# Softmax scale constant in a fused AdaLN, causal attention and mixture-of-experts kernel

A Trainium2 kernel in Tile, reviewed for correctness before it was run.

## The reference

~~~python
import numpy as np
import jax
import jax.numpy as jnp
def _softmax(x, axis=-1):
    return jax.nn.softmax(x, axis=axis)
def _gelu(x):
    return jax.nn.gelu(x, approximate=True)
def _silu(x):
    return jax.nn.silu(x)
def _sigmoid(x):
    return jax.nn.sigmoid(x)
def _layernorm(x, axis=-1, eps=1e-05):
    m = jnp.mean(x, axis=axis, keepdims=True)
    v = jnp.var(x, axis=axis, keepdims=True)
    return (x - m) / jnp.sqrt(v + eps)
def _scatter_add(tgt, idx, src, axis=0):
    return tgt.at[idx].add(src)
def _segment_sum(src, seg, n):
    return jax.ops.segment_sum(src, seg, n)
kernel_name = 'mk_adaln_d1_jaxref_r8_e7967e'
def setup_inputs(seed: int=0):
    np.random.seed(seed)
    _w = jnp.asarray
    def _L0_attn_setup():
        import jax, jax.numpy as jnp
        import numpy as np
        key = jax.random.key(seed)
        ks = jax.random.split(key, 5)
        B, S, D = (1, 512, 256)
        H, Dh = (16, 128)
        scale = 1.0 / np.sqrt(D).astype(np.float32)
        return {'x': jax.random.normal(ks[0], (B, S, D), dtype=jnp.float32), 'W_K': jax.random.normal(ks[1], (H, Dh, D), dtype=jnp.float32) * scale, 'W_Q': jax.random.normal(ks[2], (H, Dh, D), dtype=jnp.float32) * scale, 'W_V': jax.random.normal(ks[3], (H, Dh, D), dtype=jnp.float32) * scale, 'W_O': jax.random.normal(ks[4], (D, H * Dh), dtype=jnp.float32) * scale}
    _L0_attn_in = _L0_attn_setup()
    def _L0_ffn_setup():
        import jax, jax.numpy as jnp
        import numpy as np
        COST_LAMBDA = 1e-07
        HID = [128, 256, 384, 512, 128, 256, 384, 512]
        TOP_K = 2
        def _gelu(v):
            return jax.nn.gelu(v, approximate=False)
        def _forward(x, down_w, down_b, up_w, up_b, router_w, router_b, shared_w1, shared_b1, shared_w2, shared_b2, core_w, core_b, expert_params):
            E = len(expert_params)
            h = x @ down_w + down_b
            cost = jnp.array([w1.shape[0] * w1.shape[1] + w2.shape[0] * w2.shape[1] for w1, _, w2, _ in expert_params], jnp.float32)
            logits = x @ router_w + router_b - COST_LAMBDA * cost
            probs = jax.nn.softmax(logits, axis=-1)
            topv, topi = jax.lax.top_k(probs, TOP_K)
            gate = jax.nn.softmax(topv, axis=-1)
            out = jnp.zeros_like(h)
            for k in range(TOP_K):
                mask = jax.nn.one_hot(topi[..., k], E, dtype=h.dtype)
                acc = jnp.zeros_like(h)
                for e, (w1, b1, w2, b2) in enumerate(expert_params):
                    hm = h * mask[..., e:e + 1]
                    acc = acc + (_gelu(_gelu(hm) @ w1 + b1) @ w2 + b2)
                out = out + acc * gate[..., k:k + 1]
            out = out + 0.1 * (_gelu(_gelu(h) @ shared_w1 + shared_b1) @ shared_w2 + shared_b2)
            out = out @ up_w + up_b
            out = out + (_gelu(x) @ core_w + core_b)
            return out
        key = jax.random.key(seed)
        ks = iter(jax.random.split(key, 80))
        def W(shape):
            return jax.random.normal(next(ks), shape, jnp.float32) * 0.02
        B, T, D, L = (4, 256, 256, 128)
        inp = {'x': jax.random.normal(next(ks), (B, T, D), jnp.float32)}
        inp['down_w'] = W((D, L))
        inp['down_b'] = jnp.zeros((L,), jnp.float32)
        inp['up_w'] = W((L, D))
        inp['up_b'] = jnp.zeros((D,), jnp.float32)
        inp['router_w'] = W((D, len(HID)))
        inp['router_b'] = jnp.zeros((len(HID),), jnp.float32)
        inp['shared_w1'] = W((L, L))
        inp['shared_b1'] = jnp.zeros((L,), jnp.float32)
        inp['shared_w2'] = W((L, L))
        inp['shared_b2'] = jnp.zeros((L,), jnp.float32)
        inp['core_w'] = W((D, D))
        inp['core_b'] = jnp.zeros((D,), jnp.float32)
        for e, h in enumerate(HID):
            inp[f'e{e}_w1'] = W((L, h))
            inp[f'e{e}_b1'] = jnp.zeros((h,), jnp.float32)
            inp[f'e{e}_w2'] = W((h, L))
            inp[f'e{e}_b2'] = jnp.zeros((L,), jnp.float32)
        return inp
    _L0_ffn_in = _L0_ffn_setup()
    _L0_c = _w((lambda *s: np.random.randn(*s).astype(np.float32) * 0.05)(4, 256))
    _L0_wmod = _w((lambda *s: np.random.randn(*s).astype(np.float32) * 0.05)(256, 6 * 256) * 256 ** (-0.5))
    _d = {'L0_attn_x': _L0_attn_in['x'], 'L0_attn_W_K': _L0_attn_in['W_K'], 'L0_attn_W_Q': _L0_attn_in['W_Q'], 'L0_attn_W_V': _L0_attn_in['W_V'], 'L0_attn_W_O': _L0_attn_in['W_O'], 'L0_ffn_down_w': _L0_ffn_in['down_w'], 'L0_ffn_down_b': _L0_ffn_in['down_b'], 'L0_ffn_up_w': _L0_ffn_in['up_w'], 'L0_ffn_up_b': _L0_ffn_in['up_b'], 'L0_ffn_router_w': _L0_ffn_in['router_w'], 'L0_ffn_router_b': _L0_ffn_in['router_b'], 'L0_ffn_shared_w1': _L0_ffn_in['shared_w1'], 'L0_ffn_shared_b1': _L0_ffn_in['shared_b1'], 'L0_ffn_shared_w2': _L0_ffn_in['shared_w2'], 'L0_ffn_shared_b2': _L0_ffn_in['shared_b2'], 'L0_ffn_core_w': _L0_ffn_in['core_w'], 'L0_ffn_core_b': _L0_ffn_in['core_b'], 'L0_ffn_e0_w1': _L0_ffn_in['e0_w1'], 'L0_ffn_e0_b1': _L0_ffn_in['e0_b1'], 'L0_ffn_e0_w2': _L0_ffn_in['e0_w2'], 'L0_ffn_e0_b2': _L0_ffn_in['e0_b2'], 'L0_ffn_e1_w1': _L0_ffn_in['e1_w1'], 'L0_ffn_e1_b1': _L0_ffn_in['e1_b1'], 'L0_ffn_e1_w2': _L0_ffn_in['e1_w2'], 'L0_ffn_e1_b2': _L0_ffn_in['e1_b2'], 'L0_ffn_e2_w1': _L0_ffn_in['e2_w1'], 'L0_ffn_e2_b1': _L0_ffn_in['e2_b1'], 'L0_ffn_e2_w2': _L0_ffn_in['e2_w2'], 'L0_ffn_e2_b2': _L0_ffn_in['e2_b2'], 'L0_ffn_e3_w1': _L0_ffn_in['e3_w1'], 'L0_ffn_e3_b1': _L0_ffn_in['e3_b1'], 'L0_ffn_e3_w2': _L0_ffn_in['e3_w2'], 'L0_ffn_e3_b2': _L0_ffn_in['e3_b2'], 'L0_ffn_e4_w1': _L0_ffn_in['e4_w1'], 'L0_ffn_e4_b1': _L0_ffn_in['e4_b1'], 'L0_ffn_e4_w2': _L0_ffn_in['e4_w2'], 'L0_ffn_e4_b2': _L0_ffn_in['e4_b2'], 'L0_ffn_e5_w1': _L0_ffn_in['e5_w1'], 'L0_ffn_e5_b1': _L0_ffn_in['e5_b1'], 'L0_ffn_e5_w2': _L0_ffn_in['e5_w2'], 'L0_ffn_e5_b2': _L0_ffn_in['e5_b2'], 'L0_ffn_e6_w1': _L0_ffn_in['e6_w1'], 'L0_ffn_e6_b1': _L0_ffn_in['e6_b1'], 'L0_ffn_e6_w2': _L0_ffn_in['e6_w2'], 'L0_ffn_e6_b2': _L0_ffn_in['e6_b2'], 'L0_ffn_e7_w1': _L0_ffn_in['e7_w1'], 'L0_ffn_e7_b1': _L0_ffn_in['e7_b1'], 'L0_ffn_e7_w2': _L0_ffn_in['e7_w2'], 'L0_ffn_e7_b2': _L0_ffn_in['e7_b2'], 'L0_c': _L0_c, 'L0_wmod': _L0_wmod}
    _x0 = _d['L0_attn_x']
    _d['L0_attn_x'] = jax.random.normal(jax.random.fold_in(jax.random.key(seed), 1), (4, 512, 256), dtype=_x0.dtype)
    del _x0
    return _d
def reference(L0_attn_x, L0_attn_W_K, L0_attn_W_Q, L0_attn_W_V, L0_attn_W_O, L0_ffn_down_w, L0_ffn_down_b, L0_ffn_up_w, L0_ffn_up_b, L0_ffn_router_w, L0_ffn_router_b, L0_ffn_shared_w1, L0_ffn_shared_b1, L0_ffn_shared_w2, L0_ffn_shared_b2, L0_ffn_core_w, L0_ffn_core_b, L0_ffn_e0_w1, L0_ffn_e0_b1, L0_ffn_e0_w2, L0_ffn_e0_b2, L0_ffn_e1_w1, L0_ffn_e1_b1, L0_ffn_e1_w2, L0_ffn_e1_b2, L0_ffn_e2_w1, L0_ffn_e2_b1, L0_ffn_e2_w2, L0_ffn_e2_b2, L0_ffn_e3_w1, L0_ffn_e3_b1, L0_ffn_e3_w2, L0_ffn_e3_b2, L0_ffn_e4_w1, L0_ffn_e4_b1, L0_ffn_e4_w2, L0_ffn_e4_b2, L0_ffn_e5_w1, L0_ffn_e5_b1, L0_ffn_e5_w2, L0_ffn_e5_b2, L0_ffn_e6_w1, L0_ffn_e6_b1, L0_ffn_e6_w2, L0_ffn_e6_b2, L0_ffn_e7_w1, L0_ffn_e7_b1, L0_ffn_e7_w2, L0_ffn_e7_b2, L0_c, L0_wmod):
    def _L0_attn_ref(x, W_K, W_Q, W_V, W_O):
        import jax, jax.numpy as jnp
        import numpy as np
        b, pos, d_model = x.shape
        d_head = W_K.shape[1]
        k = jnp.einsum('ihd,bpd->biph', W_K, x)
        q = jnp.einsum('ihd,bpd->biph', W_Q, x)
        v = jnp.einsum('ihd,bpd->biph', W_V, x)
        scores = jnp.einsum('biph,biqh->biqp', k, q)
        mask = jnp.tril(jnp.ones((pos, pos), dtype=x.dtype))
        masked = scores * mask - jnp.float32(10000000000.0) * (1.0 - mask)
        attn = jax.nn.softmax(masked / jnp.sqrt(jnp.float32(d_head)), axis=-1)
        z = jnp.einsum('biqp,biph->biqh', attn, v)
        z_flat = jnp.transpose(z, (0, 2, 1, 3)).reshape(b, pos, -1)
        out = jnp.einsum('df,bqf->bqd', W_O, z_flat)
        return out
    def _L0_ffn_ref(x, down_w, down_b, up_w, up_b, router_w, router_b, shared_w1, shared_b1, shared_w2, shared_b2, core_w, core_b, e0_w1, e0_b1, e0_w2, e0_b2, e1_w1, e1_b1, e1_w2, e1_b2, e2_w1, e2_b1, e2_w2, e2_b2, e3_w1, e3_b1, e3_w2, e3_b2, e4_w1, e4_b1, e4_w2, e4_b2, e5_w1, e5_b1, e5_w2, e5_b2, e6_w1, e6_b1, e6_w2, e6_b2, e7_w1, e7_b1, e7_w2, e7_b2):
        import jax, jax.numpy as jnp
        import numpy as np
        COST_LAMBDA = 1e-07
        HID = [128, 256, 384, 512, 128, 256, 384, 512]
        TOP_K = 2
        def _gelu(v):
            return jax.nn.gelu(v, approximate=False)
        def _forward(x, down_w, down_b, up_w, up_b, router_w, router_b, shared_w1, shared_b1, shared_w2, shared_b2, core_w, core_b, expert_params):
            E = len(expert_params)
            h = x @ down_w + down_b
            cost = jnp.array([w1.shape[0] * w1.shape[1] + w2.shape[0] * w2.shape[1] for w1, _, w2, _ in expert_params], jnp.float32)
            logits = x @ router_w + router_b - COST_LAMBDA * cost
            probs = jax.nn.softmax(logits, axis=-1)
            topv, topi = jax.lax.top_k(probs, TOP_K)
            gate = jax.nn.softmax(topv, axis=-1)
            out = jnp.zeros_like(h)
            for k in range(TOP_K):
                mask = jax.nn.one_hot(topi[..., k], E, dtype=h.dtype)
                acc = jnp.zeros_like(h)
                for e, (w1, b1, w2, b2) in enumerate(expert_params):
                    hm = h * mask[..., e:e + 1]
                    acc = acc + (_gelu(_gelu(hm) @ w1 + b1) @ w2 + b2)
                out = out + acc * gate[..., k:k + 1]
            out = out + 0.1 * (_gelu(_gelu(h) @ shared_w1 + shared_b1) @ shared_w2 + shared_b2)
            out = out @ up_w + up_b
            out = out + (_gelu(x) @ core_w + core_b)
            return out
        ep = [(e0_w1, e0_b1, e0_w2, e0_b2), (e1_w1, e1_b1, e1_w2, e1_b2), (e2_w1, e2_b1, e2_w2, e2_b2), (e3_w1, e3_b1, e3_w2, e3_b2), (e4_w1, e4_b1, e4_w2, e4_b2), (e5_w1, e5_b1, e5_w2, e5_b2), (e6_w1, e6_b1, e6_w2, e6_b2), (e7_w1, e7_b1, e7_w2, e7_b2)]
        return _forward(x, down_w, down_b, up_w, up_b, router_w, router_b, shared_w1, shared_b1, shared_w2, shared_b2, core_w, core_b, ep)
    x = L0_attn_x
    mod = (_silu(L0_c) @ L0_wmod).reshape(L0_c.shape[0], 6, 1, -1)
    sa, ca, ga, sb, cb, gb = (mod[:, 0], mod[:, 1], mod[:, 2], mod[:, 3], mod[:, 4], mod[:, 5])
    ga = (2 * (ga >= 0) - 1) * jnp.maximum(jnp.abs(ga), 0.25)
    gb = (2 * (gb >= 0) - 1) * jnp.maximum(jnp.abs(gb), 0.25)
    h = _layernorm(x, axis=-1) * (1 + ca) + sa
    x = x + ga * _L0_attn_ref(h, L0_attn_W_K, L0_attn_W_Q, L0_attn_W_V, L0_attn_W_O)
    h = _layernorm(x, axis=-1) * (1 + cb) + sb
    x = x + gb * _L0_ffn_ref(h, L0_ffn_down_w, L0_ffn_down_b, L0_ffn_up_w, L0_ffn_up_b, L0_ffn_router_w, L0_ffn_router_b, L0_ffn_shared_w1, L0_ffn_shared_b1, L0_ffn_shared_w2, L0_ffn_shared_b2, L0_ffn_core_w, L0_ffn_core_b, L0_ffn_e0_w1, L0_ffn_e0_b1, L0_ffn_e0_w2, L0_ffn_e0_b2, L0_ffn_e1_w1, L0_ffn_e1_b1, L0_ffn_e1_w2, L0_ffn_e1_b2, L0_ffn_e2_w1, L0_ffn_e2_b1, L0_ffn_e2_w2, L0_ffn_e2_b2, L0_ffn_e3_w1, L0_ffn_e3_b1, L0_ffn_e3_w2, L0_ffn_e3_b2, L0_ffn_e4_w1, L0_ffn_e4_b1, L0_ffn_e4_w2, L0_ffn_e4_b2, L0_ffn_e5_w1, L0_ffn_e5_b1, L0_ffn_e5_w2, L0_ffn_e5_b2, L0_ffn_e6_w1, L0_ffn_e6_b1, L0_ffn_e6_w2, L0_ffn_e6_b2, L0_ffn_e7_w1, L0_ffn_e7_b1, L0_ffn_e7_w2, L0_ffn_e7_b2)
    return x
~~~

## The kernel before

This version gave wrong values:

~~~text
output 0 (4, 512, 256): relative error 4.023e-02 (under 2e-2 is asked for); farthest at (3, 477, 92): -0.19093510508537292 for 0.11070966720581055
~~~

~~~python
from contextlib import ExitStack
import numpy as np
import concourse.bass as bass
import concourse.tile as tile
from concourse import mybir
from concourse.bass import ts
from concourse.masks import make_causal_mask, make_identity
from concourse._compat import with_exitstack
F32 = mybir.dt.float32
AF = mybir.ActivationFunctionType
ALU = mybir.AluOpType
AX = mybir.AxisListType
PSUM = bass.MemoryType.PSUM
P = 128
B, S, D = 4, 512, 256
H, DH = 16, 128
NT = S // P
DC = D // P
HG = 4
NG = H // HG
L = 128
HID = (128, 256, 384, 512, 128, 256, 384, 512)
E = len(HID)
NCH = sum(HID) // P
COST_LAMBDA = 1e-07
LN_EPS = 1e-05
SCALE = 1.0 / 16.0
MASKED = -1e10 * SCALE
M_DOWN, M_UP, M_CORE, M_ROUTER = 0, DC * L, DC * L + D, DC * L + D + DC * D
M_END = M_ROUTER + DC * E
C_B1, C_B2, C_DOWN = 0, NCH + 1, NCH + 1 + E + 1
C_END = C_DOWN + 1
R_UP, R_CORE, R_ROUTER, R_COST, R_DESC = 0, D, 2 * D, 2 * D + E, 2 * D + 2 * E
R_END = R_DESC + E
@with_exitstack
def adaln_attention_moe_kernel(
    ctx: ExitStack,
    tc: tile.TileContext,
    x: bass.AP,
    wq: bass.AP,
    wk: bass.AP,
    wv: bass.AP,
    wo: bass.AP,
    w1: bass.AP,
    w2: bass.AP,
    mats: bass.AP,
    cols: bass.AP,
    rows: bass.AP,
    c_t: bass.AP,
    wmod: bass.AP,
    out: bass.AP,
):
    nc = tc.nc
    const = ctx.enter_context(tc.tile_pool(name="const", bufs=1))
    work = ctx.enter_context(tc.tile_pool(name="work", bufs=2))
    small = ctx.enter_context(tc.tile_pool(name="small", bufs=2))
    psum = ctx.enter_context(tc.tile_pool(name="psum", bufs=2, space=PSUM))
    cT = const.tile([P, DC, B], F32, tag="cT", name="cT")
    nc.scalar.dma_start(cT, c_t.rearrange("(c p) b -> p c b", p=P))
    wm = []
    for c in range(DC):
        wm.append(work.tile([P, 6 * D], F32, tag="v", name=f"wmod_{c}"))
        nc.scalar.dma_start(wm[c], wmod[ts(c, P), :])
    xs = []
    for b in range(B):
        xs.append(const.tile([P, NT, D], F32, tag=f"x{b}", name=f"x{b}"))
        nc.sync.dma_start(
            xs[b], x[b * S : (b + 1) * S, :].rearrange("(t p) d -> p t d", p=P)
        )
    wq_g, wk_g, wv_g, wo_g = [], [], [], []
    for g in range(NG):
        for held, src, nm in ((wv_g, wv, "wv"), (wq_g, wq, "wq"), (wk_g, wk, "wk")):
            t = const.tile([P, DC, HG * DH], F32, tag=f"{nm}{g}", name=f"{nm}{g}")
            nc.sync.dma_start(
                t, src[:, ts(g, HG * DH)].rearrange("(c p) n -> p c n", p=P)
            )
            held.append(t)
        t = const.tile([P, HG, D], F32, tag=f"wo{g}", name=f"wo{g}")
        nc.sync.dma_start(
            t, wo[ts(g, HG * DH), :].rearrange("(h p) d -> p h d", p=P)
        )
        wo_g.append(t)
    mt = const.tile([P, M_END], F32, tag="mats", name="mats")
    nc.gpsimd.dma_start(mt, mats)
    ct = const.tile([P, C_END], F32, tag="cols", name="cols")
    nc.gpsimd.dma_start(ct, cols)
    rt = const.tile([P, R_END], F32, tag="rows", name="rows")
    nc.gpsimd.dma_start(rt, rows.partition_broadcast(P))
    w1t = const.tile([P, NCH + 1, P], F32, tag="w1", name="w1")
    nc.gpsimd.dma_start(w1t, w1.rearrange("p (c n) -> p c n", n=P))
    w2t = const.tile([P, NCH + 1, L], F32, tag="w2", name="w2")
    nc.gpsimd.dma_start(w2t, w2.rearrange("p (c n) -> p c n", n=L))
    down_w = mt[:, M_DOWN:M_UP].rearrange("p (c n) -> p c n", n=L)
    up_w = mt[:, M_UP:M_CORE]
    core_w = mt[:, M_CORE:M_ROUTER].rearrange("p (c n) -> p c n", n=D)
    router_w = mt[:, M_ROUTER:M_END].rearrange("p (c n) -> p c n", n=E)
    b1 = ct[:, C_B1:C_B2]
    ident = const.tile([P, P], F32, tag="ident", name="ident")
    make_identity(nc, ident)
    mask = const.tile([P, P], F32, tag="mask", name="mask")
    make_causal_mask(nc, mask, mask_val=MASKED)
    sel = const.tile([E, E, P], F32, tag="sel", name="sel")
    nc.gpsimd.memset(sel, 0.0)
    nc.gpsimd.affine_select(
        out=sel,
        in_=sel,
        compare_op=ALU.not_equal,
        fill=1.0,
        base=0,
        pattern=[[-1, E], [0, P]],
        channel_multiplier=1,
    )
    sc_e = small.tile([P, DC, B], F32, tag="silu_e", name="sc_e")
    nc.scalar.activation(sc_e, cT, AF.Exp, scale=-1.0)
    sc_d = small.tile([P, DC, B], F32, tag="silu_d", name="sc_d")
    nc.vector.tensor_scalar(sc_d, sc_e, 1.0, None, ALU.add)
    sc_r = small.tile([P, DC, B], F32, tag="silu_r", name="sc_r")
    nc.vector.reciprocal(sc_r, sc_d)
    sc = small.tile([P, DC, B], F32, tag="silu", name="sc")
    nc.vector.tensor_mul(sc, cT, sc_r)
    modr = work.tile([B, 6 * D], F32, tag="attnT", name="modr", bufs=1)
    for n in range(3):
        pm = psum.tile([P, 512], F32, tag="pj", name=f"pm_{n}")
        for c in range(DC):
            nc.tensor.matmul(
                pm[:B, :],
                lhsT=sc[:, c, :],
                rhs=wm[c][:, ts(n, 512)],
                start=(c == 0),
                stop=(c == DC - 1),
            )
        nc.vector.tensor_copy(modr[:, ts(n, 512)], pm[:B, :])
    pt = psum.tile([P, 8, B], F32, tag="tr", name="pt_mod")
    firsts = [0, P, D, D + P, 3 * D, 3 * D + P, 4 * D, 4 * D + P]
    for i, f in enumerate(firsts):
        nc.tensor.transpose(pt[:, i, :], modr[:, f : f + P], ident[:B, :B])
    modT = const.tile([P, 8, B], F32, tag="modT", name="modT")
    for i in (0, 4):
        nc.vector.tensor_copy(modT[:, i : i + 2, :], pt[:, i : i + 2, :])
        nc.vector.tensor_scalar(
            modT[:, i + 2 : i + 4, :], pt[:, i + 2 : i + 4, :], 1.0, None, ALU.add
        )
    gates = const.tile([B, 2, D], F32, tag="gates", name="gates")
    for i, f in enumerate((2 * D, 5 * D)):
        g = modr[:, f : f + D]
        sgn = work.tile([B, D], F32, tag="gate0", name=f"g_sgn_{i}")
        nc.vector.tensor_scalar(sgn, g, 0.0, 2.0, ALU.is_ge, ALU.mult)
        mag = work.tile([B, D], F32, tag="gate1", name=f"g_mag_{i}")
        nc.vector.tensor_scalar(mag, g, -1.0, None, ALU.mult)
        nc.vector.scalar_tensor_tensor(mag, mag, 0.25, g, op0=ALU.max, op1=ALU.max)
        nc.vector.scalar_tensor_tensor(
            gates[:, i, :], sgn, 1.0, mag, op0=ALU.subtract, op1=ALU.mult
        )
    def gate_rows(b: int, which: int):
        pg = psum.tile([P, D], F32, tag="pj", name=f"pg_{b}_{which}")
        nc.tensor.matmul(
            pg, lhsT=sel[:B, b, :], rhs=gates[:, which, :], start=True, stop=True
        )
        t = work.tile([P, D], F32, tag=f"gate{which}", name=f"gate_{b}_{which}")
        nc.scalar.copy(t, pg)
        return t
    def norm_stats(b: int, which: int):
        st = small.tile([P, NT, 6], F32, tag="st", name=f"st_{b}_{which}")
        mv = small.tile([P, NT, 2], F32, tag=f"mv{which}", name=f"mv_{b}_{which}", bufs=4)
        for t in range(NT):
            nc.vector.bn_stats(st[:, t, :], xs[b][:, t, :])
            nc.vector.bn_aggr(mv[:, t, :], st[:, t, :])
        ve = small.tile([P, NT], F32, tag="ve", name=f"ve_{b}_{which}")
        nc.vector.tensor_scalar(ve, mv[:, :, 1], LN_EPS, None, ALU.add)
        sd = small.tile([P, NT], F32, tag="sd", name=f"sd_{b}_{which}")
        nc.scalar.activation(sd, ve, AF.Sqrt)
        r0 = small.tile([P, NT], F32, tag="r0", name=f"r0_{b}_{which}")
        nc.vector.reciprocal(r0, sd)
        nt = small.tile([P, NT], F32, tag="nt", name=f"nt_{b}_{which}")
        nc.vector.tensor_mul(nt, r0, r0)
        nc.vector.tensor_mul(nt, nt, ve)
        nc.vector.tensor_scalar(nt, nt, -0.5, 1.5, ALU.mult, ALU.add)
        rstd = small.tile([P, NT], F32, tag=f"rstd{which}", name=f"rstd_{b}_{which}", bufs=4)
        nc.vector.tensor_mul(rstd, r0, nt)
        return mv, rstd
    def normed(b: int, which: int, mv, rstd):
        xn = work.tile([P, NT, D], F32, tag="xn", name=f"xn_{b}_{which}", bufs=1)
        for t in range(NT):
            nc.vector.tensor_scalar(
                xn[:, t, :],
                xs[b][:, t, :],
                mv[:, t, 0:1],
                rstd[:, t : t + 1],
                ALU.subtract,
                ALU.mult,
            )
        return xn
    def modulated(b: int, which: int, xn):
        hT = work.tile([P, DC, S], F32, tag="hT", name=f"hT_{b}_{which}", bufs=5)
        for c in range(DC):
            ptr = psum.tile([P, S], F32, tag="tr", name=f"ptn_{b}_{which}_{c}")
            for t in range(NT):
                nc.tensor.transpose(ptr[:, ts(t, P)], xn[:, t, ts(c, P)], ident)
            nc.vector.tensor_scalar(
                hT[:, c, :],
                ptr,
                modT[:, 4 * which + 2 + c, b : b + 1],
                modT[:, 4 * which + c, b : b + 1],
                ALU.mult,
                ALU.add,
            )
        return hT
    stats1 = [norm_stats(b, 0) for b in range(B)]
    hTs: dict[int, bass.AP] = {}
    gate_a: dict[int, bass.AP] = {}
    vs: dict[tuple[int, int], bass.AP] = {}
    def start_batch(b: int):
        hTs[b] = modulated(b, 0, normed(b, 0, *stats1[b]))
        gate_a[b] = gate_rows(b, 0)
    def values(b: int, g: int):
        v = work.tile([P, NT, HG * DH], F32, tag="v", name=f"v_{b}_{g}")
        for t in range(NT):
            pv = psum.tile([P, HG * DH], F32, tag="pj", name=f"pv_{b}_{g}_{t}")
            for c in range(DC):
                nc.tensor.matmul(
                    pv,
                    lhsT=hTs[b][:, c, ts(t, P)],
                    rhs=wv_g[g][:, c, :],
                    start=(c == 0),
                    stop=(c == DC - 1),
                )
            if t % 2:
                nc.vector.tensor_copy(v[:, t, :], pv)
            else:
                nc.scalar.copy(v[:, t, :], pv)
        vs[b, g] = v
    def project(b: int, h: int):
        g, j = divmod(h, HG)
        got = []
        for nm, w, scale in (("q", wq_g, SCALE), ("k", wk_g, 1.0)):
            pp = psum.tile([P, S], F32, tag="pj", name=f"p{nm}_{b}_{h}")
            for c in range(DC):
                nc.tensor.matmul(
                    pp,
                    lhsT=w[g][:, c, ts(j, DH)],
                    rhs=hTs[b][:, c, :],
                    start=(c == 0),
                    stop=(c == DC - 1),
                )
            t = work.tile([P, S], F32, tag=f"{nm}T", name=f"{nm}T_{b}_{h}")
            nc.scalar.activation(t, pp, AF.Copy, scale=scale)
            got.append(t)
        return got
    def first_col(i: int) -> int:
        return P * i * (i + 1) // 2
    def weights(b: int, h: int, qT, kT):
        e = work.tile([P, first_col(NT)], F32, tag="e", name=f"e_{b}_{h}")
        for i in range(NT):
            n = (i + 1) * P
            ps = psum.tile([P, S], F32, tag="sc", name=f"ps_{b}_{h}_{i}", bufs=3)
            nc.tensor.matmul(
                ps[:, :n], lhsT=qT[:, ts(i, P)], rhs=kT[:, :n], start=True, stop=True
            )
            nc.vector.tensor_tensor(ps[:, ts(i, P)], ps[:, ts(i, P)], mask, ALU.add)
            nmax = small.tile([P, 1], F32, tag="nmax", name=f"nmax_{b}_{h}_{i}", bufs=4)
            nc.vector.tensor_reduce(nmax, ps[:, :n], AX.X, ALU.max, negate=True)
            ei = e[:, first_col(i) : first_col(i) + n]
            tot = small.tile([P, 1], F32, tag="tot", name=f"tot_{b}_{h}_{i}", bufs=4)
            nc.scalar.activation(ei, ps[:, :n], AF.Exp, bias=nmax, accum_out=tot)
            inv = small.tile([P, 1], F32, tag="inv", name=f"inv_{b}_{h}_{i}", bufs=4)
            nc.vector.reciprocal(inv, tot)
            nc.vector.tensor_scalar(ei, ei, inv, None, ALU.mult)
        return e
    def turned(b: int, h: int, e):
        aT = work.tile([P, NT, S], F32, tag="attnT", name=f"attnT_{b}_{h}", bufs=1)
        for i in range(NT):
            ptr = psum.tile([P, NT, P], F32, tag="tr", name=f"pta_{b}_{h}_{i}")
            for c in range(i + 1):
                nc.tensor.transpose(
                    ptr[:, c, :], e[:, first_col(i) + c * P : first_col(i) + (c + 1) * P], ident
                )
            nc.vector.tensor_copy(aT[:, : i + 1, ts(i, P)], ptr[:, : i + 1, :])
        return aT
    def mixed(b: int, h: int, aT):
        g, j = divmod(h, HG)
        pz = psum.tile([P, S], F32, tag="av", name=f"pz_{b}_{h}", bufs=1)
        for c in range(NT):
            nc.tensor.matmul(
                pz[:, c * P :],
                lhsT=vs[b, g][:, c, ts(j, DH)],
                rhs=aT[:, c, c * P :],
                start=(c == 0),
                stop=(c == NT - 1),
            )
        z = work.tile([P, S], F32, tag="z", name=f"z_{b}_{h}", bufs=6)
        nc.scalar.copy(z, pz)
        return z
    def pair(a: bass.AP) -> bass.AP:
        return a.unsqueeze(1).to_broadcast([P, 2, a.shape[-1]])
    def project_out(b: int, g: int, zs):
        for u in range(NT // 2):
            po = psum.tile([P, 2, D], F32, tag="pj", name=f"po_{b}_{g}_{u}")
            for t in range(2):
                for j in range(HG):
                    nc.tensor.matmul(
                        po[:, t, :],
                        lhsT=zs[j][:, ts(2 * u + t, P)],
                        rhs=wo_g[g][:, j, :],
                        start=(j == 0),
                        stop=(j == HG - 1),
                    )
            tmp = work.tile([P, 2, D], F32, tag="tmp", name=f"tmp_{b}_{g}_{u}")
            nc.vector.tensor_tensor(tmp, po, pair(gate_a[b]), ALU.mult)
            xu = xs[b][:, 2 * u : 2 * u + 2, :]
            nc.gpsimd.tensor_tensor(xu, xu, tmp, ALU.add)
    def each(a: bass.AP) -> bass.AP:
        return a.unsqueeze(2).to_broadcast([P, NT, E])
    def row(at: int) -> bass.AP:
        return rt[:, at : at + E].unsqueeze(1).to_broadcast([P, NT, E])
    def route(b: int, hT):
        def t3(nm):
            return small.tile([P, NT, E], F32, tag=f"r_{nm}", name=f"r_{nm}_{b}")
        def t2(nm):
            return small.tile([P, NT], F32, tag=f"r_{nm}", name=f"r_{nm}_{b}")
        pl = psum.tile([P, NT, E], F32, tag="pj", name=f"pl_{b}")
        for t in range(NT):
            for c in range(DC):
                nc.tensor.matmul(
                    pl[:, t, :],
                    lhsT=hT[:, c, ts(t, P)],
                    rhs=router_w[:, c, :],
                    start=(c == 0),
                    stop=(c == DC - 1),
                )
        lg, mx, sm = t3("lg"), t2("mx"), t2("sm")
        nc.vector.tensor_tensor(lg, pl, row(R_ROUTER), ALU.add)
        nc.vector.tensor_tensor(lg, lg, row(R_COST), ALU.subtract)
        nc.vector.tensor_reduce(mx, lg, AX.X, ALU.max)
        nc.vector.tensor_tensor(lg, lg, each(mx), ALU.subtract)
        nc.scalar.activation(lg, lg, AF.Exp)
        nc.vector.tensor_reduce(sm, lg, AX.X, ALU.add)
        nc.vector.reciprocal(sm, sm)
        nc.vector.tensor_tensor(lg, lg, each(sm), ALU.mult)
        def top(nm):
            m, s, first, hot = t2("m" + nm), t3("s" + nm), t2("f" + nm), t3("h" + nm)
            nc.vector.tensor_reduce(m, lg, AX.X, ALU.max)
            nc.vector.tensor_tensor(s, lg, each(m), ALU.is_equal)
            nc.vector.tensor_tensor(s, s, row(R_DESC), ALU.mult)
            nc.vector.tensor_reduce(first, s, AX.X, ALU.max)
            nc.vector.tensor_tensor(hot, s, each(first), ALU.is_equal)
            return m, hot
        m1, hot1 = top("1")
        nc.vector.scalar_tensor_tensor(lg, hot1, -2.0, lg, op0=ALU.mult, op1=ALU.add)
        m2, hot2 = top("2")
        g1, g2 = t2("g1"), t2("g2")
        nc.vector.tensor_tensor(g2, m2, m1, ALU.subtract)
        nc.scalar.activation(g2, g2, AF.Exp)
        nc.vector.tensor_scalar(g1, g2, 1.0, None, ALU.add)
        nc.vector.reciprocal(g1, g1)
        nc.vector.tensor_mul(g2, g2, g1)
        nc.vector.tensor_tensor(hot1, hot1, each(g1), ALU.mult)
        nc.vector.tensor_tensor(hot2, hot2, each(g2), ALU.mult)
        gt = small.tile([P, NT, E], F32, tag="r_gt", name=f"r_gt_{b}", bufs=B)
        nc.vector.tensor_tensor(gt, hot1, hot2, ALU.add)
        return gt
    h2Ts: dict[int, bass.AP] = {}
    routed: dict[int, bass.AP] = {}
    normed2: dict[int, bass.AP] = {}
    def after_attention(b: int):
        normed2[b] = normed(b, 1, *norm_stats(b, 1))
    def before_ffn(b: int):
        h2Ts[b] = modulated(b, 1, normed2[b])
        routed[b] = route(b, h2Ts[b])
    start_batch(0)
    order = [(b, h) for b in range(B) for h in range(H)]
    last = None
    group = []
    due = None
    for b, h in [*order, (B, 0)]:
        if b < B:
            if h % HG == 0:
                values(b, h // HG)
            qk = project(b, h)
        if last is not None:
            aT = turned(*last)
        if b < B:
            e = weights(b, h, *qk)
        if due is not None:
            before_ffn(due)
            due = None
        if last is not None:
            lb, lh, _ = last
            group.append(mixed(lb, lh, aT))
            if len(group) == HG:
                project_out(lb, lh // HG, group)
                group = []
            if lh == H - 1:
                after_attention(lb)
                due = lb
        if b < B:
            last = (b, h, e)
            if h == H // 2 and b + 1 < B:
                start_batch(b + 1)
    gb1 = const.tile([P, NCH], F32, tag="gb1", name="gb1")
    nc.scalar.activation(gb1, b1[:, :NCH], AF.Gelu)
    pc = psum.tile([P, 1], F32, tag="pj", name="pc")
    for c in range(NCH):
        nc.tensor.matmul(
            pc, lhsT=w2t[:, c, :], rhs=gb1[:, c : c + 1], start=(c == 0), stop=(c == NCH - 1)
        )
    b2s = small.tile([P, 1], F32, tag="b2s", name="b2s")
    nc.vector.tensor_reduce(b2s, ct[:, C_B2 : C_B2 + E], AX.X, ALU.add)
    nc.vector.scalar_tensor_tensor(
        b2s, ct[:, C_B2 + E : C_B2 + E + 1], 0.1, b2s, op0=ALU.mult, op1=ALU.add
    )
    cvec = const.tile([P, 1], F32, tag="cvec", name="cvec")
    nc.vector.tensor_tensor(cvec, pc, b2s, ALU.add)
    obias = const.tile([P, D], F32, tag="obias", name="obias")
    nc.vector.tensor_tensor(obias, rt[:, R_UP:R_CORE], rt[:, R_CORE:R_ROUTER], ALU.add)
    chunks = [(e, c) for e, n in enumerate(HID) for c in range(n // P)]
    def ffn(b: int):
        hT = h2Ts[b]
        pd = psum.tile([P, S], F32, tag="pj", name=f"pd_{b}")
        for c in range(DC):
            nc.tensor.matmul(
                pd, lhsT=down_w[:, c, :], rhs=hT[:, c, :], start=(c == 0), stop=(c == DC - 1)
            )
        gh = work.tile([P, S], F32, tag="qT", name=f"gh_{b}")
        nc.scalar.activation(gh, pd, AF.Gelu, bias=ct[:, C_DOWN : C_DOWN + 1])
        gx = work.tile([P, DC, S], F32, tag="v", name=f"gx_{b}")
        nc.scalar.activation(gx, hT, AF.Gelu)
        pgt = psum.tile([E, NT, P], F32, tag="tr", name=f"pgt_{b}")
        for t in range(NT):
            nc.tensor.transpose(pgt[:, t, :], routed[b][:, t, :], ident)
        gT = work.tile([E, S], F32, tag="z", name=f"gT_{b}", bufs=6)
        nc.vector.tensor_copy(gT, pgt.rearrange("e t p -> e (t p)"))
        acc = psum.tile([P, S], F32, tag="av", name=f"acc_{b}", bufs=1)
        def second(i, act):
            nc.tensor.matmul(acc, lhsT=w2t[:, i, :], rhs=act, start=(i == 0), stop=(i == NCH))
        spread, waiting = None, []
        for i in range(NCH + 1):
            if i < NCH and chunks[i][1] == 0:
                spread = psum.tile([P, S], F32, tag="tr", name=f"spread_{b}_{i}")
                nc.tensor.matmul(
                    spread, lhsT=sel[:, chunks[i][0], :], rhs=gT, start=True, stop=True
                )
            ph = psum.tile([P, S], F32, tag="sc", name=f"ph_{b}_{i}", bufs=3)
            nc.tensor.matmul(ph, lhsT=w1t[:, i, :], rhs=gh, start=True, stop=True)
            if len(waiting) == 2:
                second(*waiting.pop(0))
            hid = work.tile([P, S], F32, tag="kT", name=f"hid_{b}_{i}")
            nc.scalar.activation(hid, ph, AF.Gelu, bias=b1[:, i : i + 1])
            act = work.tile([P, S], F32, tag="z", name=f"act_{b}_{i}", bufs=6)
            if i < NCH:
                nc.vector.scalar_tensor_tensor(
                    act, hid, gb1[:, i : i + 1], spread, op0=ALU.subtract, op1=ALU.mult
                )
            else:
                nc.vector.tensor_scalar(act, hid, 0.1, None, ALU.mult)
            waiting.append((i, act))
        for w in waiting:
            second(*w)
        oT = work.tile([P, S], F32, tag="z", name=f"oT_{b}", bufs=6)
        nc.scalar.activation(oT, acc, AF.Identity, bias=cvec)
        gate_b = gate_rows(b, 1)
        for u in range(NT // 2):
            py = psum.tile([P, 2, D], F32, tag="pj", name=f"py_{b}_{u}")
            for t in range(2):
                tok = ts(2 * u + t, P)
                for c in range(DC):
                    nc.tensor.matmul(
                        py[:, t, :],
                        lhsT=gx[:, c, tok],
                        rhs=core_w[:, c, :],
                        start=(c == 0),
                        stop=False,
                    )
                nc.tensor.matmul(py[:, t, :], lhsT=oT[:, tok], rhs=up_w, start=False, stop=True)
            y = work.tile([P, 2, D], F32, tag="tmp", name=f"y_{b}_{u}")
            nc.vector.tensor_tensor(y, py, pair(obias), ALU.add)
            nc.vector.tensor_tensor(y, y, pair(gate_b), ALU.mult)
            nc.gpsimd.tensor_tensor(y, y, xs[b][:, 2 * u : 2 * u + 2, :], ALU.add)
            r0 = b * S + 2 * u * P
            nc.sync.dma_start(
                out[r0 : r0 + 2 * P, :].rearrange("(t p) d -> p t d", p=P), y
            )
    ffn(0)
    before_ffn(due)
    for b in range(1, B):
        ffn(b)
def kernel(**inputs):
    import concourse.bacc as _bacc
    from concourse.bass_utils import run_bass_kernel_spmd as _run
    a = {k.removeprefix("L0_"): np.asarray(v) for k, v in inputs.items()}
    def chunked(w):
        return w.reshape(-1, P, w.shape[1]).transpose(1, 0, 2).reshape(P, -1)
    firsts = [a[f"ffn_e{e}_w1"] for e in range(E)] + [a["ffn_shared_w1"]]
    seconds = [a[f"ffn_e{e}_w2"] for e in range(E)] + [a["ffn_shared_w2"]]
    b1s = [a[f"ffn_e{e}_b1"] for e in range(E)] + [a["ffn_shared_b1"]]
    b2s = [a[f"ffn_e{e}_b2"] for e in range(E)] + [a["ffn_shared_b2"]]
    cost = np.float32(COST_LAMBDA) * np.array([2 * L * h for h in HID], np.float32)
    packed = {
        "x": a["attn_x"].reshape(B * S, D),
        "wq": a["attn_W_Q"].reshape(H * DH, D).T,
        "wk": a["attn_W_K"].reshape(H * DH, D).T,
        "wv": a["attn_W_V"].reshape(H * DH, D).T,
        "wo": a["attn_W_O"].T,
        "w1": np.concatenate(firsts, axis=1),
        "w2": np.concatenate([chunked(w) for w in seconds], axis=1),
        "mats": np.concatenate(
            [
                chunked(a["ffn_down_w"]),
                a["ffn_up_w"],
                chunked(a["ffn_core_w"]),
                chunked(a["ffn_router_w"]),
            ],
            axis=1,
        ),
        "cols": np.concatenate(
            [np.concatenate(b1s).reshape(-1, P).T, np.stack(b2s, axis=1), a["ffn_down_b"][:, None]],
            axis=1,
        ),
        "rows": np.concatenate(
            [
                a["ffn_up_b"],
                a["ffn_core_b"],
                a["ffn_router_b"],
                cost,
                np.arange(E, 0, -1).astype(np.float32),
            ]
        ),
        "c_t": a["c"].T,
        "wmod": a["wmod"],
    }
    nc = _bacc.Bacc("TRN2", target_bir_lowering=False, num_devices=1)
    arrays, args = {}, []
    for name, v in packed.items():
        v = np.ascontiguousarray(v)
        arrays[f"in_{name}"] = v
        args.append(
            nc.dram_tensor(
                f"in_{name}", v.shape, mybir.dt.from_np(v.dtype), kind="ExternalInput"
            ).ap()
        )
    args.append(nc.dram_tensor("out_0", (B * S, D), F32, kind="ExternalOutput").ap())
    with tile.TileContext(nc) as tc:
        adaln_attention_moe_kernel(tc, *args)
    r = _run(nc, [arrays], core_ids=[0])
    return r.results[0]["out_0"].reshape(B, S, D)
~~~

## The change

The kernel computes one AdaLN block: modulated layer norm, 16-head causal attention, a gated residual, then a second modulated norm and a top-2 expert FFN with its own gated residual. The change derives the attention scale from the head width, `SCALE = 1.0 / DH**0.5`, as the reference does with `jnp.sqrt(jnp.float32(d_head))`. The scale is folded into the query evacuation in `project`, and the additive mask value `MASKED` follows from it.

~~~diff
--- before.py
+++ after.py
@@ -23,9 +23,9 @@
 E = len(HID)
 NCH = sum(HID) // P
 COST_LAMBDA = 1e-07
 LN_EPS = 1e-05
-SCALE = 1.0 / 16.0
+SCALE = 1.0 / DH**0.5
 MASKED = -1e10 * SCALE
 M_DOWN, M_UP, M_CORE, M_ROUTER = 0, DC * L, DC * L + D, DC * L + D + DC * D
 M_END = M_ROUTER + DC * E
 C_B1, C_B2, C_DOWN = 0, NCH + 1, NCH + 1 + E + 1
~~~

## The check

The check is the build for the chip, then a run in the instruction-level simulator with its race detector on. The run must end, and the outputs must be finite and agree with the reference within bounds. The ways it can end:

A. it passes
B. a data race: two accesses to the same memory (SBUF, PSUM or DRAM) that nothing orders, a PSUM bank conflict among them
C. a semaphore race: a wait that different increments can meet, or an increment or clear that is not ordered with a wait and can change what the wait sees
D. deadlock or hang: instructions wait on each other for ever, whether the build finds the cycle, the simulator stops, or the run times out
E. NaN or inf turns up in an output or on the way
F. wrong values: finite, but they differ from the reference by more than the check allows
G. a read of memory that was never written or still holds another tile's data, or an access out of bounds
H. the build refuses the kernel: no space, an operand or instruction that the hardware rules do not allow, or a check of the builder such as low-precision accumulation
I. the chip stops the program with an error

## The review, before the run

**What the change touches.** `SCALE` has two uses: `(("q", wq_g, SCALE), ("k", wk_g, 1.0))` in `project`, and `MASKED = -1e10 * SCALE`. `DH` is bound above the new line, so the expression is the Python float 0.08839. No shape, tile, tag, instruction or order changes. The earlier version built, ran to the end and was compared with finite output, so slots, banks, semaphores and initialisation carry over.

**Is the scale now right?** The reference divides the masked scores by sqrt(128) = 11.314. The old factor, 1/16, shrank every logit by 0.707. The query is now scaled once and the key by 1.0. `Exp` with `bias=nmax` adds no further scale. The masked value is about -8.8e8, which still gives exactly 0 after `Exp`. Each diagonal row keeps its own key, so `tot` is at least 1.

**Does the old scale explain the whole 4.0e-2?** This is the least trusted point, because a second fault could hide underneath.
- The gates are clamped to about ±0.25, since `wmod` and `c` are tiny.
- The attention output variance is about 8·Σa², from 2048 terms of weight variance 1/256. The error in x therefore has variance about 0.5·Σ(a−a')².
- For unit-variance logits Σ(a−a')² is near 0.31/n for long rows and smaller for short ones. Averaged over 512 rows, that gives an error of 0.03 to 0.045 on an RMS near 1, which matches the report.
- The quoted farthest point, 0.30 off at token 477, is large for a row that long. It needs concentrated attention in some heads. `W_K` and `attn_x` have the same element count and related keys, so correlated peaks are possible. A single flipped `gb` sign would also fit, but one column of 1024 adds only about 0.003.

**Remaining mathematics, checked for a second fault.**
- Modulation: `firsts` picks sa, ca, sb and cb. `modT` adds 1 to slots 2, 3, 6 and 7, which `4 * which + 2 + c` reads. Safe.
- Gates: `sgn` is 0 or 2, minus 1, times max(-g, 0.25, g). Safe.
- Norm: `bn_aggr` supplies the mean and variance, eps is added, and there is one Newton step. Safe.
- Residual order: `start_batch(b+1)` reads `xs[b+1]` before any `project_out` of that batch. `after_attention` follows the fourth group. Safe.
- Causal layout: block i uses keys `:n`, and the mask falls only on `ts(i, P)`. `mixed` reads `aT[:, c, c * P :]`, all of it written by `turned`. Safe.
- PSUM accumulation: c = 0 with `start` covers all 512 columns of `pz`. In `po` and `py`, each t group finishes before the next one starts. Safe.
- Output projection: `wo` is `W_O.T`, with rows in head-major order as in `z_flat`. Safe.
- Routing: `R_DESC` holds 8..1, so ties go to the lowest index. g1 and g2 are the softmax of the two probabilities. Safe.
- Experts: a masked-out expert yields gelu(b1)@w2 + b2, and the gates sum to 1. So `cvec` plus `(hid - gb1) * spread` is exact algebra. The shared branch takes 0.1. Safe.
- Packing: `cols` is 21 + 9 + 1 columns and `mats` is 256 + 256 + 512 + 16. Both match the offsets. Safe.
- GELU: the FFN's local `_gelu` is exact, and the kernel uses `AF.Gelu`. Routing flips move the output by under 1e-3.

**Reuse.** `hT` has 5 slots. At worst there are four `h2T` tiles plus one retiring `hT`. `z` has 6 slots, for four heads plus slack. Both are unchanged.

**Numerics.** Everything is fp32. Logits grow by 1.41, and the row maximum is subtracted before `Exp`.

A 0.94, B 0.005, C 0.003, D 0.003, E 0.004, F 0.04, G 0.002, H 0.002, I 0.001

Forecast: A.

## The result

The version passed the check.

## Why

The comparison of two versions decides the main point. They differ in one line, `SCALE = 1.0 / 16.0` against `SCALE = 1.0 / DH**0.5`. The first gave a relative error of 4.023e-02 against a limit of 2e-2, and the second passed.

**Scale.** The reference divides by `jnp.sqrt(jnp.float32(d_head))`, and `d_head` is 128, so the factor is 0.08839. The old 0.0625 is one over the square root of `D` = 256, the model width. Every logit was 0.707 of its right size, so the softmax was too flat but still finite and summed to one.

`SCALE` acts on the scores once, through `(("q", wq_g, SCALE), ("k", wk_g, 1.0))`, and `Exp` in `weights` carries `bias=nmax` and no scale. Putting `SCALE` on both rows would have divided by 128. Moving it into the `Exp` would also have required scaling `nmax`.

**Mask.** `MASKED = -1e10 * SCALE` moved from -6.25e8 to about -8.8e8. Both underflow to zero after the row maximum is subtracted, so this second use of the constant cannot explain the difference between the runs. The mask goes on `ps[:, ts(i, P)]` before the `tensor_reduce`. Taking the maximum first could have let a masked score set it.

**Shared banks.** `po` and `py` hold two accumulation groups in one PSUM bank. Each group is finished, the closing `up_w` matmul of `py` included, before the next `start` is issued. The Trainium skill's PSUM page says that a starting matmul clears the written bits of the whole bank in the quadrants it writes. With the `j` loop outside the `t` loop, the second group's start would have made the first group overwrite its partial sum.

**Slots.** The `hT` tiles come in the order h1(0), h1(1), h2(0), h1(2), h2(1), h1(3), h2(2), h2(3), over five slots. When h2(3) is written, only h2(0), h2(1) and h2(2) can still be needed; the last use of h1(3) is already behind it in code order. `ffn(0)` also stands before the final `before_ffn(due)`. The change touches none of this, and the earlier version already ran to its end.

**Residual.** `project_out` adds into `xs[b]` on GpSimd, and `after_attention` reads it only after the fourth group. The framework draws these dependencies from the tile accesses. Calling `after_attention` one group earlier would have normalised an unfinished residual without any race.

**What is not settled.** The passing error is not printed, only that it is within bounds. The earlier report's farthest point, `(3, 477, 92): -0.19093510508537292 for 0.11070966720581055`, is not explained by the scale on the unit-variance estimate. For independent unit-variance logits over 478 keys, the scale error has a spread near 0.25·sqrt(8·0.31/478) = 0.018, and the point is 0.30 off.

That estimate may not fit the data. `W_K` is drawn from `ks[1]` of `jax.random.split(key, 5)` and `L0_attn_x` from `jax.random.fold_in(jax.random.key(seed), 1)`, with 524288 elements each. If the two derived keys coincide, each row of `W_K` is one token's row over 16, that token's key has a component near 16 in one head, and its logit there has variance near 3. A few heads would then be far more concentrated, and the scale error in some long rows far larger.

A flipped sign in `gb` for that batch and column would also fit in size. `gelu(x) @ core_w` has a spread near 0.2, so a flip moves the output by about 2·0.25·0.2 = 0.1, and 0.30 is three such spreads. The gate jumps from -0.25 to 0.25 at zero. One such column adds about 0.003 to the whole relative error, so it could remain in the passing version. No run that isolates the gates or prints the attention weights is shown, so neither cause is established.

## On a chip

The Trainium skill's page "ScalarE: Activation LUTs" says that activation functions are evaluated as fitted cubics, with `Exp` measured up to 165 units in the last place off over [1, 2) on trn2; whether the simulator reproduces such errors is not shown. Small differences could matter at the gate's sign test and at near-ties in the top-2 routing, which are discontinuous in the code. A run on a chip is not shown.

## The review in hindsight

The forecast was right. The deciding step was to compare the factor with the reference and then ask whether it accounted for the reported size: "The old factor, 1/16, shrank every logit by 0.707", followed by an estimate of 0.03 to 0.045 against a reported 4.0e-2. That made a second fault of comparable size less likely, and the line-by-line check of the rest closed most other places.

One step was left open. For the farthest point the review wrote that "It needs concentrated attention in some heads" and offered related keys, without carrying that through to a number. Its figure of 0.31/n, which assumes unit-variance logits, gives a spread of about 0.018 at token 477, so 0.30 would be some seventeen spreads away. That agrees with its remark that concentration is needed, and the two draws in `setup_inputs` make concentration plausible. It then named the alternative, a flipped `gb` sign, and rightly bounded its share at 0.003. Either reading left the forecast standing: concentration enlarges an error that comes from the scale, and the flip is too small to fail the check.

## What to carry to other kernels

When a change corrects one constant after a wrong-value report, estimate how large an error the old constant would have caused and compare it with the reported figure; a match makes a second large fault less likely but does not rule it out. Independent errors add in squares, so an estimate of 0.03 against a reported 0.040 would leave 0.027, which is still above the limit here. Follow every use of the constant, since here it also set the mask value, and check that the scale is applied exactly once. Test the farthest point against the same estimate separately, and check the estimate's assumptions against how the inputs are drawn, because a small fault in a discontinuous place can stay under a bound on the whole output.
